# A change to a kernel

A Trainium2 kernel in Tile for eight cores. Each change is traced through the code before it is run; then its result is given, and at the end why.

## The inputs

From the reference program:

~~~python
kernel_name = 'mk_conv_preact_d2_conv_nchw8_9cf242'
_drawn_inputs = setup_float32
def setup_float32(seed: int = 0):
    np.random.seed(seed)
    _w = jnp.asarray
    def _rec_inputs():
        import jax
        import jax.numpy as jnp
        _gk = jax.random.key(0)
        x = -0.0001546 + 1 * jax.random.normal(jax.random.fold_in(_gk, 1), (8, 8, 1024, 1024), jnp.float32)
        return x
    x = _rec_inputs()
    def _L0_conv_setup():
        import jax, jax.numpy as jnp
        import numpy as np
        key = jax.random.key(0)
        k1, k2, k3 = jax.random.split(key, 3)
        x = jax.random.normal(k1, (16, 8, 1024, 1024), dtype=jnp.float32)
        weight = jax.random.normal(k2, (8, 8, 3, 3), dtype=jnp.float32) * 0.1
        bias = jax.random.normal(k3, (8,), dtype=jnp.float32) * 0.1
        return {'x': x, 'weight': weight, 'bias': bias}
    _L0_conv_all = _L0_conv_setup()
    _L0_conv_in = {k: v for k, v in _L0_conv_all.items() if k in ('weight', 'bias', )}
    del _L0_conv_all
    def _L1_conv_setup():
        import jax, jax.numpy as jnp
        import numpy as np
        import math
        B, C_IN, C_OUT = (32, 8, 8)
        H, W = (1024, 1024)
        KH, KW = (3, 3)
        STRIDE = 1
        PAD = 1
        key = jax.random.key(0)
        k1, k2, k3 = jax.random.split(key, 3)
        stdv = math.sqrt(1.0 / (C_IN * KH * KW))
        x = jax.random.normal(k1, (B, C_IN, H, W), dtype=jnp.float32)
        weight = jax.random.uniform(k2, (C_OUT, C_IN, KH, KW), dtype=jnp.float32, minval=-stdv, maxval=stdv)
        bias = jax.random.uniform(k3, (C_OUT,), dtype=jnp.float32, minval=-stdv, maxval=stdv)
        return {'input': x, 'weight': weight, 'bias': bias}
    _L1_conv_all = _L1_conv_setup()
    _L1_conv_in = {k: v for k, v in _L1_conv_all.items() if k in ('weight', 'bias', )}
    del _L1_conv_all
    return {
        "x": x,
        "L0_conv_weight": _L0_conv_in["weight"],
        "L0_conv_bias": _L0_conv_in["bias"],
        "L1_conv_weight": _L1_conv_in["weight"],
        "L1_conv_bias": _L1_conv_in["bias"],
    }
def setup_float32(seed=0):
    import zlib
    import numpy as np
    out = dict(_drawn_inputs(seed))
    spreads = {}
    factors = {}
    for name, (base, spread) in spreads.items():
        noise = np.random.default_rng([zlib.crc32(name.encode()), seed]).standard_normal(out[name].shape)
        drawn = base * np.exp(spread * noise) if base else spread * noise
        out[name] = jnp.asarray(drawn.astype(out[name].dtype))
    for name, factor in factors.items():
        out[name] = (out[name] * factor).astype(out[name].dtype)
    return out
def setup_inputs():
    return {k: jnp.asarray(v).astype(jnp.bfloat16) for k, v in setup_float32(0).items()}
~~~

## The kernel

This version passes the check below.

~~~python
import numpy as np
from concourse import mybir, bass
from concourse.libnrt import PhysicalAddress, get_dma_mask_from_physical, logical_to_physical_core_id
FP32 = mybir.dt.float32
BF16 = mybir.dt.bfloat16
ALU = mybir.AluOpType
ACTF = mybir.ActivationFunctionType
ENG = mybir.EngineType
NIMG, C, H, W = 8, 8, 1024, 1024
NBLK, RB = 11, 14
PITCH = W + 2
MAIN = RB * C
NARM = 512
EPS = 1e-5
SPACING = 145
TOP = {r: (SPACING * (r - 1) + 1) // 2 * 2 for r in range(1, 8)}
CUT = [0, 152, 294, 438, 584, 732, 878, 1024]
OWN = {r: (CUT[r - 1], CUT[r]) for r in range(1, 8)}
DEPTH = 7
SEQ = NIMG * NBLK
ACT_BLKS = (1, 3, 5, 7, 9)
DVE_BLKS = (0, 2, 4, 6, 8, 10)
ORDER = [1, 0] + list(range(2, NBLK))
FIRST = [1, 0, NBLK - 1] + list(range(2, NBLK - 1))
SPLIT = 7
NPC = 36
def input_shard_spec():
    return {}
def own_parts(rank, blk):
    lo, hi = OWN[rank]
    r0 = TOP[rank] + blk * RB
    a, b = max(lo, r0), min(hi, r0 + RB)
    return a, b, (a - r0) * C, (b - r0) * C
def store_order(i):
    order = []
    ranks = (1, 4, 5, 2, 3, 6, 7)
    if i == 0:
        free = {r: 0.0 for r in "LBA"}
        for k, b in enumerate(ORDER):
            for link, group in (("L", (1,)), ("B", (4, 5)), ("A", (2, 3, 6, 7))):
                size = sum(own_parts(r, b)[3] - own_parts(r, b)[2] for r in group) * 2.0 * PITCH
                free[link] = max(free[link], 1600.0 * k) + size / (434.0 if link == "L" else 216.0)
                order += [(free[link], ranks.index(r), r, k) for r in group]
    else:
        for r in ranks:
            rows = [own_parts(r, b)[1] - own_parts(r, b)[0] for b in ORDER]
            order += [(sum(rows[:k + 1]) / sum(rows), ranks.index(r), r, k) for k in range(NBLK)]
    return [(r, k) for _, _, r, k in sorted(order)]
def shared_consts():
    k = np.arange(128)
    row = np.where(k < 112, k // 8, np.where(k < 120, -1, 14))
    ch = k % 8
    rowmask = np.zeros((128, 3, RB), np.float32)
    for dy in range(3):
        for r in range(RB):
            rowmask[:, dy, r] = row == r + dy - 1
    ident = np.zeros((128, MAIN), np.float32)
    for m in range(MAIN):
        ident[m, m] = 1.0
    gsel = np.zeros((128, 128), np.float32)
    for g in range(4):
        gsel[g, :] = ch // 2 == g
    rep = np.zeros((128, 128), np.float32)
    for c in range(8):
        rep[c, :] = ch == c
    wide = np.concatenate([a.reshape(128, -1) for a in (rowmask, ident)], axis=1)
    return wide, np.concatenate([rep[0:8], gsel[0:8]], axis=1)
def core_consts():
    n = 2.0 * H * W
    pc = np.zeros((8, 128, NPC), np.float32)
    pc[:, :, 24:26] = 1.0
    for rank in TOP:
        for p in range(MAIN):
            g = (p % C) // 2
            own = [float(own_parts(rank, b)[2] <= p < own_parts(rank, b)[3]) for b in (0, NBLK - 1)]
            for seg, wt in enumerate((own[0], own[1], 3.0, NBLK - 5.0, len(DVE_BLKS) - 2.0, sum(own) + NBLK - 2.0)):
                pc[rank, p, seg * 4 + g] = wt * W / n
            pc[rank, p, 28 + g] = 1.0 / n
            pc[rank, p, 32 + g] = W / n
        if TOP[rank] == 0:
            pc[rank, 112:120, 24] = 0.0
        if TOP[rank] + NBLK * RB == H:
            pc[rank, 120:128, 25] = 0.0
    pc[:, :, 26:28] = 1.0 - pc[:, :, 24:26]
    return pc
def root_of(arm):
    rank = arm.logical % 8
    root = PhysicalAddress.from_phys(
        logical_to_physical_core_id(arm.logical - rank, arm.node_id_4, trn_type="TRN2"), node_id=arm.node_id_4)
    return rank, root
def kernel(tc, ins, outs):
    nc = tc.nc
    x, out = ins["x"], outs[0]
    pid = nc.partition_id()
    k = (pid + 6) % 7
    top = (k * SPACING + 1) // 2 * 2
    wide, few = shared_consts()
    wide_d = nc.inline_tensor(wide, name="wide_consts")
    few_d = nc.inline_tensor(few, name="few_consts")
    pc_d = nc.inline_tensor(core_consts(), name="core_consts")
    with tc.sbuf_pool(name="const", bufs=1) as cp, tc.sbuf_pool(name="img", bufs=1) as xp, \
            tc.sbuf_pool(name="landp", bufs=1) as lp:
        land = lp.tile([MAIN, 7, DEPTH, PITCH], BF16, name="land")
        T = [[cp.tile([4, 8, 2], FP32, name=f"T{w}_{i}") for i in range(NIMG)] for w in range(2)]
        XT = [xp.tile([128, NBLK, PITCH], BF16, name=f"X{j}") for j in range(4)]
        X = [XT[i % 4] for i in range(NIMG)]
        cst = cp.tile([128, wide.shape[1]], FP32, name="cst")
        fews = cp.tile([8, 256], FP32, name="fews")
        pcs = cp.tile([128, NPC], FP32, name="pcs")
        wt = [cp.tile([8, 73], BF16, name=f"wt{l}") for l in range(2)]
        zero = cp.tile([4, 2], FP32, name="zero")
        rowmask = cst[:, 0:42].rearrange("p (d r) -> p d r", d=3)
        ident = cst[:, 42:42 + MAIN]
        rep = fews[:, 0:128]
        gsel = fews[0:4, 128:256]
        G = pcs[0:MAIN, 0:24].rearrange("p (s g) -> p s g", s=6)
        def load(i):
            t = X[i]
            def block(b):
                nc.sync.dma_start(out=t[0:MAIN, b, 1:1 + W],
                                  in_=x[i, :, bass.ds(top + b * RB, RB), :].rearrange("c r w -> r c w"))
            for b in range(NBLK):
                block(b)
            nc.sync.dma_start(out=t[112:120, 0, 1:1 + W], in_=x[i, :, bass.ds((top + H - 1) % H, 1), :].rearrange("c r w -> c (r w)"))
            nc.sync.dma_start(out=t[112:120, 1:NBLK, 1:1 + W],
                              in_=x[i, :, bass.ds(top + RB - 1, 10 * RB), :].rearrange("c (b r) w -> c b r w", r=RB)[:, :, 0, :])
            nc.sync.dma_start(out=t[120:128, 0:NBLK - 1, 1:1 + W],
                              in_=x[i, :, bass.ds(top + RB, 10 * RB), :].rearrange("c (b r) w -> c b r w", r=RB)[:, :, 0, :])
            nc.sync.dma_start(out=t[120:128, NBLK - 1, 1:1 + W], in_=x[i, :, bass.ds((top + NBLK * RB) % H, 1), :].rearrange("c r w -> c (r w)"))
        nc.scalar.dma_start(out=fews[:], in_=few_d[:, :])
        nc.scalar.dma_start(out=cst[:], in_=wide_d[:, :])
        nc.gpsimd.dma_start(out=pcs[:], in_=pc_d[bass.ds(pid, 1), :, :].rearrange("o p f -> (o p) f"))
        for l in range(2):
            nc.gpsimd.dma_start(out=wt[l][:, 0:72].rearrange("i (o k) -> i o k", k=9), in_=ins[f"L{l}_conv_weight"].rearrange("o i h w -> i o (h w)"))
            nc.gpsimd.dma_start(out=wt[l][:, 72:73], in_=ins[f"L{l}_conv_bias"].rearrange("(c o) -> c o", o=1))
        load(0)
        nc.vector.memset(zero[:], 0.0)
        probe = cp.tile([4, 8, 2], FP32, name="probe")
        shared = [land[:], probe[:]] + [T[w][i][:] for w in range(2) for i in range(NIMG)]
        with tc.collective(replica_groups=[list(range(8))], shared_outs=shared, sems=3 * NIMG + 8 * DEPTH + 1) as cc:
            cc.wait_entry_barrier(synchronizes=shared)
            arr = cc.sems[2 * NIMG:2 * NIMG + 7 * DEPTH]
            cred = cc.sems[2 * NIMG + 7 * DEPTH:2 * NIMG + 8 * DEPTH]
            gone = cc.sems[2 * NIMG + 8 * DEPTH + 1:]
            def xchg(w, i, sl):
                return cc.remote_dma_broadcast_einops(T[w][i][:], sl[:], remote_sem=cc.sems[w * NIMG + i], repeat="R p f -> S p R f")
            def opening():
                inc = cc.remote_dma_broadcast_einops(probe[:], zero[:], remote_sem=cc.sems[2 * NIMG + 8 * DEPTH], repeat="R p f -> S p R f")
                cc.wait_inc(cc.sems[2 * NIMG + 8 * DEPTH], inc, acquire=[probe[:]])
            with tc.If(pid == 0) as cmp:
                opening()
                sink(tc, nc, cc, out, land, arr, cred, xchg, T, zero)
            with cmp.Else():
                with tc.sbuf_pool(name="small", bufs=3) as sp, tc.sbuf_pool(name="wconst", bufs=1) as wp, \
                        tc.psum_pool(name="pconv", bufs=3) as pp, tc.psum_pool(name="psm", bufs=2) as ps:
                    opening()
                    with tc.manual_schedule(engines={ENG.PE, ENG.DVE, ENG.Activation, ENG.Pool}):
                        worker(tc, nc, cc, locals())
def sink(tc, nc, cc, out, land, arr, cred, xchg, T, zero):
    for i in range(NIMG):
        for w in range(2):
            inc = xchg(w, i, zero)
            cc.wait_inc(cc.sems[w * NIMG + i], inc, acquire=[T[w][i][:]])
    for arm in tc.SwitchCoreId([ENG.Pool, ENG.SP, ENG.Activation], n=NARM):
        rank, root = root_of(arm)
        if rank:
            continue
        n = 0
        for i in range(NIMG):
            for r, k in store_order(i):
                b = ORDER[k]
                q = i * NBLK + k
                s = q % DEPTH
                phys = logical_to_physical_core_id(arm.logical + r, arm.node_id_4, trn_type="TRN2")
                m_in = get_dma_mask_from_physical(phys, root.phys)
                a0, a1, p0, p1 = own_parts(r, b)
                slot = land[p0:p1, r - 1, s, :]
                cc.wait_inc(arr[s * 7 + r - 1], bin(m_in).count("1"), acquire=[slot])
                eng = nc.sync if n % 2 == 0 else nc.scalar
                n += 1
                eng.dma_start(out=out[i, :, a0:a1, :].rearrange("c r w -> r c w"), in_=slot[:, 1:1 + W])
                if q + DEPTH < SEQ:
                    m_out = get_dma_mask_from_physical(root.phys, phys)
                    dst = PhysicalAddress.from_phys(phys, node_id=arm.node_id_4)
                    cc.remote_sem_update(cred[s], pid=dst.pnc, routing_id=dst.rid, dma_engine_mask=m_out & -m_out, release=[slot])
def worker(tc, nc, cc, env):
    cp, sp, wp, pp, ps = env["cp"], env["sp"], env["wp"], env["pp"], env["ps"]
    X, T, wt, pcs, land, G = (env[n] for n in ("X", "T", "wt", "pcs", "land", "G"))
    rowmask, gsel, rep, ident = (env[n] for n in ("rowmask", "gsel", "rep", "ident"))
    arr, cred, gone, load = env["arr"], env["cred"], env["gone"], env["load"]
    AX = mybir.AxisListType.X
    repb = wp.tile([8, 128], BF16, name="repb")
    junk = wp.tile([MAIN, W], BF16, name="junk")
    blank = wp.tile([128, 512], BF16, name="blank")
    one = wp.tile([128, 1], FP32, name="one")
    gb16 = wp.tile([MAIN, 4], BF16, name="gb16")
    sums = [wp.tile([4, 2], FP32, name=f"sums{j}") for j in range(2)]
    base, base_sum, bias_col, wexps = [], [], [], []
    ND, NA, NP = 2 * len(DVE_BLKS), len(ACT_BLKS), 2 * len(ACT_BLKS)
    def xchg(w, i, sl):
        inc = env["xchg"](w, i, sl)
        cc.wait_inc(cc.sems[w * NIMG + i], inc, acquire=[T[w][i][:]])
    def warm(n):
        d = ps.tile([128, 512], FP32, name="warm", tag="sm")
        for _ in range(n):
            nc.tensor.matmul(d[:], lhsT=blank[:, 0:128], rhs=blank[:], start=True, stop=True)
    def expand(l):
        wexp = ps.tile([128, 73], FP32, name="wexp", tag="sm")
        nc.tensor.matmul(wexp[:], lhsT=repb[:], rhs=wt[l][:], start=True, stop=True)
        we = wp.tile([128, 73], FP32, name=f"we{l}")
        nc.scalar.copy(out=we[:], in_=wexp[:])
        wexps.append(we)
    def build(l):
        w9 = wexps[l][:, 0:72].rearrange("p (o k) -> p o k", k=9)
        b_ = wp.tile([128, 3, RB, C], FP32, name=f"base{l}")
        tmp = wp.tile([128, 2, 3, RB, C], FP32, name="basetmp")
        bs = wp.tile([128, MAIN], FP32, name=f"bsum{l}")
        bf = b_[:].rearrange("p d r c -> p d (r c)")
        base.append(b_[:].rearrange("p d r c -> p (d r c)"))
        base_sum.append(bs)
        bias_col.append(wexps[l][0:MAIN, 72:73])
        def term(dy, dst):
            wv = w9[:, :, dy * 3:dy * 3 + 3].rearrange("p o d -> p d o")
            wv = wv.unsqueeze(2).to_broadcast([128, 3, RB, C])
            mv = rowmask[:, dy, :].unsqueeze(1).unsqueeze(3).to_broadcast([128, 3, RB, C])
            nc.gpsimd.tensor_tensor(out=dst, in0=wv, in1=mv, op=ALU.mult)
        def add(dst, a, b):
            nc.gpsimd.tensor_tensor(out=dst, in0=a, in1=b, op=ALU.add)
        yield term(0, b_[:])
        yield term(1, tmp[:, 0])
        yield term(2, tmp[:, 1])
        yield add(b_[:], b_[:], tmp[:, 0])
        yield add(b_[:], b_[:], tmp[:, 1])
        yield add(bs[:], bf[:, 0, :], bf[:, 1, :])
        yield add(bs[:], bs[:], bf[:, 2, :])
    def aggregate(A, s, bn, lo, hi):
        nc.vector.bn_aggr(out=A[:, s, 0:2], in_=bn[:, lo:hi, :].rearrange("p a b -> p (a b)"))
    def square(A, s):
        nc.vector.tensor_tensor(out=A[:, s, 2:3], in0=A[:, s, 0:1], in1=A[:, s, 0:1], op=ALU.mult)
    def accumulate(A, s):
        nc.vector.tensor_tensor(out=A[:, s, 1:2], in0=A[:, s, 1:2], in1=A[:, s, 2:3], op=ALU.add)
    class Stats1:
        def __init__(self, i):
            self.i = i
            self.bn = sp.tile([MAIN, 2 * len(DVE_BLKS), 6], FP32, name="bn1")
            self.A = sp.tile([MAIN, 3, 3], FP32, name="A1")
            self.B = sp.tile([MAIN, len(ACT_BLKS)], FP32, name="B1")
            self.total = sums[i % 2]
        def act(self, lo, hi):
            for j in range(lo, hi):
                nc.scalar.activation(out=junk[:], in_=X[self.i][0:MAIN, ACT_BLKS[j], 1:1 + W], func=ACTF.Square, scale=1.0 / 32.0,
                                     accum_out=self.B[:, j:j + 1])
        def pe(self, lo, hi):
            if lo == 0:
                self.acc = pp.tile([MAIN, W], FP32, name="acc")
            for j in range(lo, hi):
                nc.tensor.matmul(self.acc[0:4, 0:512], lhsT=gb16[:], rhs=X[self.i][0:MAIN, ACT_BLKS[j // 2], 1 + 512 * (j % 2):513 + 512 * (j % 2)],
                                 start=j == 0, stop=j == NP - 1)
        def reduce(self):
            nc.scalar.activation(out=junk[0:4, 0:512], in_=self.acc[0:4, 0:512], func=ACTF.Identity, accum_out=self.total[:, 0:1])
        def dve(self, lo, hi):
            last = 2 * len(DVE_BLKS) - 2
            for j in range(lo, hi):
                h = j % 2
                nc.vector.bn_stats(out=self.bn[:, j, :], in_=X[self.i][0:MAIN, DVE_BLKS[j // 2], 1 + 512 * h:513 + 512 * h])
                if j == last:
                    aggregate(self.A, 0, self.bn, 0, 2)
                    aggregate(self.A, 1, self.bn, 2, last)
            if hi == last + 2:
                square(self.A, slice(0, 2))
                aggregate(self.A, 2, self.bn, last, last + 2)
                accumulate(self.A, slice(0, 2))
        def finish(self):
            A, B = self.A, self.B
            square(A, slice(2, 3))
            pst = ps.tile([4, 2], FP32, name="pst1", tag="sm")
            mm = nc.tensor.matmul
            mm(pst[:], lhsT=ident[0:4, 0:4], rhs=self.total[:], start=True, stop=False)
            for j in range(len(ACT_BLKS)):
                mm(pst[:, 1:2], lhsT=pcs[0:MAIN, 32:36], rhs=B[:, j:j + 1], start=False, stop=False)
            mm(pst[:], lhsT=G[:, 0, :], rhs=A[:, 0, 0:2], start=False, stop=False)
            mm(pst[:], lhsT=G[:, 4, :], rhs=A[:, 1, 0:2], start=False, stop=False)
            mm(pst[:], lhsT=G[:, 1, :], rhs=A[:, 2, 0:2], start=False, stop=False)
            mm(pst[:, 1:2], lhsT=G[:, 1, :], rhs=A[:, 2, 2:3], start=False, stop=True)
            sl = sp.tile([4, 2], FP32, name="sl")
            nc.vector.tensor_copy(sl[:], pst[:])
            return sl
    class Norm:
        def __init__(self, w, i):
            self.w = w
            t = X[i]
            pb = ps.tile([128, 16], FP32, name="pb", tag="sm")
            nc.tensor.matmul(pb[:], lhsT=gsel, rhs=T[w][i][:].rearrange("p r s -> p (r s)"), start=True, stop=True)
            st = sp.tile([128, 2], FP32, name="st")
            nc.vector.tensor_reduce(out=st[:], in_=pb[:].rearrange("p (r s) -> p s r", s=2), axis=AX, op=ALU.add)
            mean = st[:, 0:1]
            v = sp.tile([128, 5], FP32, name="v")
            nc.vector.tensor_scalar(out=v[:, 1:2], in0=st[:, 1:2], scalar1=EPS, scalar2=None, op0=ALU.add)
            nc.vector.scalar_tensor_tensor(out=v[:, 0:1], in0=mean, scalar=mean, in1=st[:, 1:2], op0=ALU.mult, op1=ALU.min)
            std, rstd = v[:, 2:3], v[:, 3:4]
            nc.scalar.activation(out=std, in_=v[:, 0:1], func=ACTF.Sqrt, bias=v[:, 1:2], scale=-1.0)
            ad = sp.tile([128, 2], FP32, name="ad")
            nc.vector.tensor_scalar(out=ad[:], in0=pcs[:, 26:28], scalar1=mean, scalar2=None, op0=ALU.mult)
            nc.vector.reciprocal(out=rstd, in_=std)
            def pads(lo, hi):
                nc.vector.tensor_copy(t[:, lo:hi, 0:PITCH:PITCH - 1], mean.unsqueeze(2).to_broadcast([128, hi - lo, 2]))
            def edge(e):
                rows = t[96:128, e * (NBLK - 1), 1:1 + W]
                nc.vector.tensor_scalar(out=rows, in0=rows, scalar1=pcs[96:128, 24 + e:25 + e], scalar2=ad[96:128, e:e + 1],
                                        op0=ALU.mult, op1=ALU.add)
            pads(0, SPLIT - 2)
            self.wsc = sp.tile([128, 3, MAIN], BF16, name="wsc")
            b3 = base[w].rearrange("p (a b) -> p a b", a=3)
            nc.vector.tensor_scalar(out=self.wsc[:, 0, :], in0=b3[:, 0, :], scalar1=rstd, scalar2=None, op0=ALU.mult)
            nc.vector.scalar_tensor_tensor(out=self.wsc[:, 1, :], in0=b3[:, 1, :], scalar=rstd, in1=ident, op0=ALU.mult, op1=ALU.add)
            nc.vector.tensor_tensor(out=v[:, 4:5], in0=mean, in1=rstd, op=ALU.mult)
            nc.vector.tensor_scalar(out=self.wsc[:, 2, :], in0=b3[:, 2, :], scalar1=rstd, scalar2=None, op0=ALU.mult)
            self.mr = v[:, 4:5]
            self.bias = None
            edge(0)
            pads(SPLIT - 2, NBLK)
            self.late = lambda: edge(1)
        def finish(self):
            pbias = ps.tile([MAIN, 1], FP32, name="pbias", tag="sm")
            nc.tensor.matmul(pbias[:], lhsT=base_sum[self.w][:], rhs=self.mr, start=True, stop=True)
            self.b2 = sp.tile([MAIN, 2], FP32, name="bias")
            self.bias = self.b2[:, 0:1]
            nc.vector.tensor_tensor(out=self.bias, in0=bias_col[self.w], in1=pbias[:], op=ALU.subtract)
            self.late()
    def conv(i, b, nm, bn=None, split=0):
        t = X[i]
        acc = pp.tile([MAIN, W], FP32, name="acc")
        part = [acc[:, 0:512], acc[:, 512:W]]
        if split:
            tail = ps.tile([MAIN, 512], FP32, name="tail", tag="sm")
            part[1] = tail[:]
        def mms(h):
            for d in range(3):
                nc.tensor.matmul(part[h], lhsT=nm.wsc[:, d, :], rhs=t[:, b, 512 * h + d:512 * h + d + 512],
                                 start=d == 0, stop=d == 2)
        def stat(h):
            if bn is not None:
                nc.vector.bn_stats(out=bn[:, 2 * b + h, :], in_=part[h])
        def evac(lo, hi, src):
            nc.scalar.activation(out=t[0:MAIN, b, 1 + lo:1 + hi], in_=src, func=ACTF.Identity, bias=nm.bias, scale=1.0)
        mms(0)
        if nm.bias is None:
            nm.finish()
        if split:
            stat(0)
            mms(1)
            stat(1)
            evac(0, 512, part[0])
            evac(512, W, part[1])
        else:
            mms(1)
            stat(0)
            stat(1)
            evac(0, W, acc[:])
    def conv1(i, nm, extra, fill):
        bn = sp.tile([MAIN, 2 * NBLK, 6], FP32, name="bn2")
        A = sp.tile([MAIN, 4, 3], FP32, name="A2")
        gb = sp.tile([MAIN, 16], FP32, name="gb")
        last = NBLK - 1
        for k, b in enumerate(FIRST):
            conv(i, b, nm, bn, int(k == last))
            for step in extra.get(k, ()):
                step()
            if k == 1:
                nc.vector.tensor_scalar(out=gb[:], in0=pcs[0:MAIN, 0:16], scalar1=nm.bias, scalar2=2.0, op0=ALU.mult, op1=ALU.mult)
                nc.vector.tensor_tensor(out=nm.b2[:, 1:2], in0=nm.bias, in1=nm.bias, op=ALU.mult)
            if k == 3:
                aggregate(A, 0, bn, 0, 2)
            if k == 4:
                aggregate(A, 2, bn, 2 * last, 2 * last + 2)
            if k == last - 3:
                aggregate(A, 1, bn, 2, 2 * last - 6)
                halo(i, 0)
            if k == last - 2:
                square(A, slice(0, 3))
                accumulate(A, slice(0, 3))
        fill()
        aggregate(A, 3, bn, 2 * last - 6, 2 * last)
        square(A, slice(3, 4))
        pst = ps.tile([4, 2], FP32, name="pst2", tag="sm")
        mm = nc.tensor.matmul
        mm(pst[:], lhsT=G[:, 5, :], rhs=nm.b2[:], start=True, stop=False)
        for s, g in ((0, 0), (1, 3), (2, 1), (3, 2)):
            mm(pst[:, 1:2], lhsT=gb[:, 4 * g:4 * g + 4], rhs=A[:, s, 0:1], start=False, stop=False)
            mm(pst[:], lhsT=G[:, g, :], rhs=A[:, s, 0:2], start=False, stop=False)
        mm(pst[:, 1:2], lhsT=G[:, 2, :], rhs=A[:, 3, 2:3], start=False, stop=True)
        sl = sp.tile([4, 2], FP32, name="sl")
        nc.vector.tensor_copy(sl[:], pst[:])
        return sl
    def halo(i, part):
        t = X[i]
        top, bot = ((1, SPLIT - 1), (0, SPLIT - 2)) if part == 0 else ((SPLIT - 1, NBLK), (SPLIT - 2, NBLK - 1))
        nc.sync.dma_start(out=t[112:120, top[0]:top[1], 1:1 + W], in_=t[104:112, top[0] - 1:top[1] - 1, 1:1 + W])
        nc.sync.dma_start(out=t[120:128, bot[0]:bot[1], 1:1 + W], in_=t[0:8, bot[0] + 1:bot[1] + 1, 1:1 + W])
    def send(i, places):
        for arm in tc.SwitchCoreId([ENG.Pool], n=NARM):
            rank, root = root_of(arm)
            if not rank:
                continue
            mask = get_dma_mask_from_physical(arm.pa.phys, root.phys)
            lanes = bin(mask).count("1")
            for k in places:
                if k == 0 and i:
                    cc.wait_inc(gone[i - 1], lanes * NBLK, acquire_for_writing=[X[i - 1][:]], block_collective=True)
                if k == NBLK:
                    cc.wait_inc(gone[i], lanes * NBLK, block_collective=True)
                    continue
                b = ORDER[k]
                q = i * NBLK + k
                s = q % DEPTH
                if q >= DEPTH:
                    cc.wait_inc(cred[s], 1, block_collective=True)
                _, _, p0, p1 = own_parts(rank, b)
                cc.remote_dma(land[p0:p1, rank - 1, s, :], X[i][p0:p1, b, :], remote_sem=arr[s * 7 + rank - 1], local_sem=gone[i],
                              pid=root.pnc, routing_id=root.rid, dma_engine_mask=mask)
    nc.vector.memset(one[:], 1.0)
    nc.scalar.activation(out=one[:], in_=one[:], func=ACTF.Sqrt)
    nc.vector.memset(blank[:], 0.0)
    for j in range(2):
        nc.vector.memset(sums[j][:], 0.0)
    nc.vector.tensor_copy(repb[:], rep)
    s1 = Stats1(0)
    s1.dve(0, 3)
    s1.act(0, 2)
    warm(12)
    expand(0)
    expand(1)
    for _ in build(0):
        pass
    nc.vector.tensor_copy(gb16[:], pcs[0:MAIN, 28:32])
    s1.dve(3, ND)
    s1.act(2, NA)
    s1.pe(0, 6)
    warm(2)
    s1.pe(6, 8)
    warm(2)
    s1.pe(8, NP)
    s1.reduce()
    warm(3)
    xchg(0, 0, s1.finish())
    load(1)
    load(2)
    for _ in build(1):
        pass
    warm(4)
    n1 = Norm(0, 0)
    warm(4)
    s1 = Stats1(1)
    extra = {2: [lambda: s1.dve(0, 1)], 3: [lambda: s1.act(0, 1)], 4: [lambda: s1.dve(1, 2)], 6: [lambda: s1.act(1, 2)]}
    sl2 = conv1(0, n1, extra, lambda: s1.pe(0, 4))
    halo(0, 1)
    xchg(1, 0, sl2)
    load(3)
    for i in range(NIMG):
        nxt, ahead = i + 1 < NIMG, i + 2 < NIMG
        if i == 0:
            s1.act(2, 3)
            s1.dve(2, 4)
            s1.pe(4, NP)
            s1.reduce()
        elif ahead:
            s1.pe(4, NP)
        else:
            warm(4)
        n2 = Norm(1, i)
        warm(4)
        if i == 0:
            for k in range(0, 2):
                conv(i, ORDER[k], n2)
            send(i, range(0, 2))
            s1.dve(4, ND)
            s1.act(3, 4)
            conv(i, ORDER[2], n2)
            s1.act(4, NA)
            for k in range(3, 5):
                conv(i, ORDER[k], n2)
            xchg(0, 1, s1.finish())
            s1 = Stats1(2)
            s1.dve(0, ND)
            for k in range(5, NBLK):
                conv(i, ORDER[k], n2)
                if k in (5, 6, 8):
                    s1.act((5, 6, 8).index(k), (5, 6, 8).index(k) + 1)
                if k == 8:
                    n1 = Norm(0, 1)
            send(i, range(2, NBLK))
        else:
            for k in range(NBLK):
                conv(i, ORDER[k], n2)
                if i == 1 and k == 0:
                    s1.reduce()
                    xchg(0, 2, s1.finish())
                    s1 = Stats1(3)
                if ahead and i > 1 and k == 1:
                    s1.reduce()
                if ahead and k:
                    s1.dve(*((k - 1, k) if k < NBLK - 1 else (k - 1, ND)))
                    if 2 <= k < 2 + NA:
                        s1.act(k - 2, k - 1)
                if nxt and k == 7:
                    n1 = Norm(0, i + 1)
            if i == 1:
                s1.pe(0, NP)
                s1.reduce()
            send(i, range(0, NBLK))
            if i + 3 < NIMG:
                load(i + 3)
        if nxt:
            extra = {2: [lambda: s1.act(3, 4)], 5: [lambda: s1.act(4, 5)]} if i == 0 else {}
            later = Stats1(i + 3) if i and i + 3 < NIMG else None
            filler = s1 if i == 0 else later
            sl2 = conv1(i + 1, n1, extra, (lambda: filler.pe(0, 4)) if filler else (lambda: warm(4)))
            halo(i + 1, 1)
            xchg(1, i + 1, sl2)
            if i:
                if ahead:
                    xchg(0, i + 2, s1.finish())
                s1 = later
    send(NIMG - 1, [NBLK])
~~~

## The check

Each version is built for the chip and then run in the instruction-level simulator with its race detector on. The run must end, and the outputs must be finite and agree with the reference within bounds. A version can fail by a data race, a semaphore race, a deadlock, NaN or inf, wrong values, a read of memory that it has not written, or a refusal by the build. The simulator fills memory that was never written with NaN and refuses most reads of bytes that still belong to an earlier tile. Tile gives a tile its slot at its first write; tiles of one tag take their slots in the order in which the code first writes them, while other ready work may be reordered; a deadlock over slots is found when the kernel is built. The race detector takes semaphore waits and drains, with what follows from them, as order. Queue order serves between TensorE's matmuls and transposes, except in the row-tile case below; on another engine it does not order a compute instruction's write after an earlier compute instruction's read, whatever the distance. It also counts as data races, when nothing orders them, two engines on one PSUM bank and 32-partition quadrant, reads included; two matmuls from different row tiles of one tiling mode into one bank and quadrant; and two Pool instructions in which different Q7 cores both read or both write the same 16 partitions, the cores being counted from each operand's start partition. A wait on an engine's compute instruction covers its earlier compute instructions. Most reads of SBUF or PSUM bytes last written under another tensor's name are refused, padding included.

## Change 1, to the kernel above

~~~diff
--- before.py
+++ after.py
@@ -16,7 +16,7 @@
 TOP = {r: (SPACING * (r - 1) + 1) // 2 * 2 for r in range(1, 8)}
 CUT = [0, 152, 294, 438, 584, 732, 878, 1024]
 OWN = {r: (CUT[r - 1], CUT[r]) for r in range(1, 8)}
-DEPTH = 7
+DEPTH = 5
 SEQ = NIMG * NBLK
 ACT_BLKS = (1, 3, 5, 7, 9)
 DVE_BLKS = (0, 2, 4, 6, 8, 10)
@@ -137,16 +137,15 @@
         nc.vector.memset(zero[:], 0.0)
         probe = cp.tile([4, 8, 2], FP32, name="probe")
         shared = [land[:], probe[:]] + [T[w][i][:] for w in range(2) for i in range(NIMG)]
-        with tc.collective(replica_groups=[list(range(8))], shared_outs=shared, sems=3 * NIMG + 8 * DEPTH + 1) as cc:
+        with tc.collective(replica_groups=[list(range(8))], shared_outs=shared, sems=2 * NIMG + 7 * DEPTH + 3) as cc:
             cc.wait_entry_barrier(synchronizes=shared)
             arr = cc.sems[2 * NIMG:2 * NIMG + 7 * DEPTH]
-            cred = cc.sems[2 * NIMG + 7 * DEPTH:2 * NIMG + 8 * DEPTH]
-            gone = cc.sems[2 * NIMG + 8 * DEPTH + 1:]
+            cred, gone, ready = cc.sems[2 * NIMG + 7 * DEPTH:]
             def xchg(w, i, sl):
                 return cc.remote_dma_broadcast_einops(T[w][i][:], sl[:], remote_sem=cc.sems[w * NIMG + i], repeat="R p f -> S p R f")
             def opening():
-                inc = cc.remote_dma_broadcast_einops(probe[:], zero[:], remote_sem=cc.sems[2 * NIMG + 8 * DEPTH], repeat="R p f -> S p R f")
-                cc.wait_inc(cc.sems[2 * NIMG + 8 * DEPTH], inc, acquire=[probe[:]])
+                inc = cc.remote_dma_broadcast_einops(probe[:], zero[:], remote_sem=ready, repeat="R p f -> S p R f")
+                cc.wait_inc(ready, inc, acquire=[probe[:]])
             with tc.If(pid == 0) as cmp:
                 opening()
                 sink(tc, nc, cc, out, land, arr, cred, xchg, T, zero)
@@ -182,7 +181,7 @@
                 if q + DEPTH < SEQ:
                     m_out = get_dma_mask_from_physical(root.phys, phys)
                     dst = PhysicalAddress.from_phys(phys, node_id=arm.node_id_4)
-                    cc.remote_sem_update(cred[s], pid=dst.pnc, routing_id=dst.rid, dma_engine_mask=m_out & -m_out, release=[slot])
+                    cc.remote_sem_update(cred, pid=dst.pnc, routing_id=dst.rid, dma_engine_mask=m_out & -m_out, release=[slot])
 def worker(tc, nc, cc, env):
     cp, sp, wp, pp, ps = env["cp"], env["sp"], env["wp"], env["pp"], env["ps"]
     X, T, wt, pcs, land, G = (env[n] for n in ("X", "T", "wt", "pcs", "land", "G"))
@@ -406,17 +405,17 @@
             lanes = bin(mask).count("1")
             for k in places:
                 if k == 0 and i:
-                    cc.wait_inc(gone[i - 1], lanes * NBLK, acquire_for_writing=[X[i - 1][:]], block_collective=True)
+                    cc.wait_inc(gone, lanes * NBLK, acquire_for_writing=[X[i - 1][:]], block_collective=True)
                 if k == NBLK:
-                    cc.wait_inc(gone[i], lanes * NBLK, block_collective=True)
+                    cc.wait_inc(gone, lanes * NBLK, block_collective=True)
                     continue
                 b = ORDER[k]
                 q = i * NBLK + k
                 s = q % DEPTH
                 if q >= DEPTH:
-                    cc.wait_inc(cred[s], 1, block_collective=True)
+                    cc.wait_inc(cred, 1, block_collective=True)
                 _, _, p0, p1 = own_parts(rank, b)
-                cc.remote_dma(land[p0:p1, rank - 1, s, :], X[i][p0:p1, b, :], remote_sem=arr[s * 7 + rank - 1], local_sem=gone[i],
+                cc.remote_dma(land[p0:p1, rank - 1, s, :], X[i][p0:p1, b, :], remote_sem=arr[s * 7 + rank - 1], local_sem=gone,
                               pid=root.pnc, routing_id=root.rid, dma_engine_mask=mask)
     nc.vector.memset(one[:], 1.0)
     nc.scalar.activation(out=one[:], in_=one[:], func=ACTF.Sqrt)
@@ -474,15 +473,13 @@
                 conv(i, ORDER[k], n2)
             send(i, range(0, 2))
             s1.dve(4, ND)
-            s1.act(3, 4)
-            conv(i, ORDER[2], n2)
-            s1.act(4, NA)
-            for k in range(3, 5):
+            s1.act(3, NA)
+            for k in range(2, 4):
                 conv(i, ORDER[k], n2)
             xchg(0, 1, s1.finish())
             s1 = Stats1(2)
             s1.dve(0, ND)
-            for k in range(5, NBLK):
+            for k in range(4, NBLK):
                 conv(i, ORDER[k], n2)
                 if k in (5, 6, 8):
                     s1.act((5, 6, 8).index(k), (5, 6, 8).index(k) + 1)
@@ -499,7 +496,8 @@
                 if ahead and i > 1 and k == 1:
                     s1.reduce()
                 if ahead and k:
-                    s1.dve(*((k - 1, k) if k < NBLK - 1 else (k - 1, ND)))
+                    if 2 * k <= ND:
+                        s1.dve(2 * k - 2, 2 * k)
                     if 2 <= k < 2 + NA:
                         s1.act(k - 2, k - 1)
                 if nxt and k == 7:
~~~

### Trace

1. Hunks in order.
 - `DEPTH` goes from 7 to 5, so `land` is [112, 7, 5, 1026] and slots are q % 5.
 - The semaphore count becomes 2*8 + 35 + 3 = 54. `cred`, `gone` and `ready` become single semaphores, and `opening` uses `ready`.
 - In `sink`, `remote_sem_update(cred[s], ...)` becomes `remote_sem_update(cred, ...)`.
 - In `send`, three waits and `local_sem` move to the single `gone` and `cred`.
 - Image 0 regroups `s1.act(3, NA)`, convolutions 2 to 3, `s1.finish()`, then convolutions 4 to 10.
 - In later images `s1.dve` runs two halves at a time for k = 1 to 6.

2. Space and indices. `land` per partition falls from 7*7*1026*2 = 100548 bytes to 7*5*1026*2 = 71820, so SBUF use shrinks. `arr` is sems[16:51], 35 entries, with largest index 4*7 + 6 = 34. The tail `cc.sems[51:]` holds 3 entries for three names. No name of the old layout is left: `sink` still takes `arr, cred`, and `worker` reads `env["cred"]`, `env["gone"]`.

3. `opening`. `ready` gets the eight probe broadcasts once and is waited on once, with the increment that the broadcast returns. Index 53 serves nothing else, so it stands.

4. `s1.dve` in later images. ND = 12 and last = 10. k = 1 gives (0, 2), k = 2 gives (2, 4), k = 6 gives (10, 12); k = 7 is skipped by `if 2 * k <= ND`. At j = 10 segments 0 and 1 are aggregated from bn 0:10, all written by k = 5. After j = 11, `hi == last + 2` squares segments 0 and 1, aggregates segment 2 and accumulates. All twelve halves are covered once. Could the earlier read precede its data? For i = 1 the image is 3, loaded by `load(3)` before the loop. For i = 2 it is image 4, loaded at the end of i = 1, after `send(1, ...)` waited for image 0's X to leave. Reads follow under the same tile name.

5. Image 0. `s1.dve(4, ND)` and `s1.act(3, NA)` finish B and A before `s1.finish()`; `reduce` ran before `n2`. The loops `range(0, 2)`, `range(2, 4)` and `range(4, NBLK)` cover 0 to 10 once. The act calls at k = 5, 6, 8 still cover 0 to 2 of the new Stats1(2). The `sm` tile `pst1` now comes after convolution 3 instead of 4. It is written and read back at once by `tensor_copy`, so neither of the two slots is held open.

6. Deadlock from fewer slots? A worker sends q = 0 to 4 freely, and q = 5 needs credit 0. `store_order` is increasing in k for each rank, so when the sink waits for (r, q), blocks 0 to q-1 of that rank have been handled and credit q-5 is issued. The exchanges lie after q = 1 (`xchg(0, 1)`), after q = 10 (`xchg(1, 1)`), and so on; none lies between q = 4 and q = 6, so the first blocked send moves past no exchange. The sink's own exchange waits stand first in its code and their placement by the scheduler is not printed, but the old depth also needed credits inside image 0 before `xchg(1, 1)`. No cycle is found.

7. `gone`. Image 0 sends 11 blocks, each adding `lanes`. At image 1, k = 0, the wait asks for 11*lanes before any send of image 1 is issued. All 11*lanes must be present, since no other increment exists yet. Image 7 closes with k == NBLK. Every increment on `gone` is waited for in full before the next is issued, so sharing adds no ambiguity.

8. `arr`. Slot s of rank r is sent again only after its credit, and the credit is released after the sink consumed the slot. One semaphore per slot and rank stays, so two transfers never count on one `arr` at once, provided each credit names the right slot.

9. `cred`. In the old code `cred[s]` had at most one increment outstanding: the next credit for slot s needs a further send to s, which follows the wait. Now the sink stores q = 0 on one of SP or ACT and some later block of the rank possibly on the other, and issues `cc.remote_sem_update(cred, ..., release=[slot])` for each. Before the worker reaches q = 5, credits 0 to 4 may all be issued or in flight on one semaphore. The worker's wait at q = 5 asks for one increment, q = 6 for one more.

10. Question: must credit 0 be the first to arrive? The update for slot 1 waits on slot 1's store; nothing printed makes it wait until the update for slot 0 has landed. Both go through one DMA engine, the lowest bit of `m_out`. On its page about DMA, the Trainium skill says a semaphore increment is a strongly ordered write that lands after earlier writes of that SDMA engine, across queues. On the chip that favours order, if the updates are issued in slot order. The same page warns against two in-flight DMAs sharing one semaphore, asking for one semaphore per in-flight slot, though its stated mechanism is engines finishing independently, which a one-engine update avoids.

11. Issue order in the sink: it is not under `manual_schedule`, so ready work may be reordered. Stores alternate on SP and ACT and finish independently. Whether updates on one semaphore stay in code order is not printed. If slot 1's credit came first, the worker would overwrite slot 0 while its store still read it.

12. The detector takes waits and drains, with what follows from them, as order; queue order of DMA work is not in that list. Increments 0 and 1 on `cred` have no wait between them, so the wait at q = 5 can be met by either. That is a wait that different increments can meet, and the old layout ruled it out slot by slot.

13. Weighing. Stats regrouping, space, `ready` and `gone` close. The one open place is the shared `cred`: up to five unacknowledged remote increments against waits of one each. A semaphore race reported there is the forecast. The counterweight is the single-engine mask, which may be credited as order; then nothing else found would stop a pass.

Verdict before the run: it fails with a semaphore race (chance of passing: 42 in 100).

### Result

The version failed with a semaphore race.

~~~text
concourse.bass_interp.WorkerRaceCondition: Worker process crashed during simulation: 2 (exit code 1), 3 (exit code 1), 6 (exit code 1), 7 (exit code 1)
Worker 2 raised bass_rust.SemaphoreRace: Pool (I-117762) waits for semaphore $152 collective_51_88 >= 1, which can be met by core 0 (I-203) (incremented it to 1) and also by core 0 (I-215) (incremented it to 3): on hardware the wait may pass after either.
(The other workers' errors are in this exception's `raised`, and on stderr.)
~~~

## Trying a fix

Steps 9 to 12 found it: on worker 2, Pool's `cred` wait (>= 1) can be met by core 0's I-203 or I-215. Each slot needs its own credit. Shared `gone` likely slips too: arms pad to the largest `lanes` total while the next image's sends add to it.

~~~diff
--- before.py
+++ after.py
@@ -138,8 +138,9 @@
         probe = cp.tile([4, 8, 2], FP32, name="probe")
         shared = [land[:], probe[:]] + [T[w][i][:] for w in range(2) for i in range(NIMG)]
-        with tc.collective(replica_groups=[list(range(8))], shared_outs=shared, sems=2 * NIMG + 7 * DEPTH + 3) as cc:
+        with tc.collective(replica_groups=[list(range(8))], shared_outs=shared, sems=3 * NIMG + 8 * DEPTH + 1) as cc:
             cc.wait_entry_barrier(synchronizes=shared)
             arr = cc.sems[2 * NIMG:2 * NIMG + 7 * DEPTH]
-            cred, gone, ready = cc.sems[2 * NIMG + 7 * DEPTH:]
+            cred = cc.sems[2 * NIMG + 7 * DEPTH:2 * NIMG + 8 * DEPTH]
+            *gone, ready = cc.sems[2 * NIMG + 8 * DEPTH:]
             def xchg(w, i, sl):
                 return cc.remote_dma_broadcast_einops(T[w][i][:], sl[:], remote_sem=cc.sems[w * NIMG + i], repeat="R p f -> S p R f")
@@ -182,5 +183,5 @@
                     m_out = get_dma_mask_from_physical(root.phys, phys)
                     dst = PhysicalAddress.from_phys(phys, node_id=arm.node_id_4)
-                    cc.remote_sem_update(cred, pid=dst.pnc, routing_id=dst.rid, dma_engine_mask=m_out & -m_out, release=[slot])
+                    cc.remote_sem_update(cred[s], pid=dst.pnc, routing_id=dst.rid, dma_engine_mask=m_out & -m_out, release=[slot])
 def worker(tc, nc, cc, env):
     cp, sp, wp, pp, ps = env["cp"], env["sp"], env["wp"], env["pp"], env["ps"]
@@ -406,7 +407,7 @@
             for k in places:
                 if k == 0 and i:
-                    cc.wait_inc(gone, lanes * NBLK, acquire_for_writing=[X[i - 1][:]], block_collective=True)
+                    cc.wait_inc(gone[i - 1], lanes * NBLK, acquire_for_writing=[X[i - 1][:]], block_collective=True)
                 if k == NBLK:
-                    cc.wait_inc(gone, lanes * NBLK, block_collective=True)
+                    cc.wait_inc(gone[i], lanes * NBLK, block_collective=True)
                     continue
                 b = ORDER[k]
@@ -414,7 +415,7 @@
                 s = q % DEPTH
                 if q >= DEPTH:
-                    cc.wait_inc(cred, 1, block_collective=True)
+                    cc.wait_inc(cred[s], 1, block_collective=True)
                 _, _, p0, p1 = own_parts(rank, b)
-                cc.remote_dma(land[p0:p1, rank - 1, s, :], X[i][p0:p1, b, :], remote_sem=arr[s * 7 + rank - 1], local_sem=gone,
+                cc.remote_dma(land[p0:p1, rank - 1, s, :], X[i][p0:p1, b, :], remote_sem=arr[s * 7 + rank - 1], local_sem=gone[i],
                               pid=root.pnc, routing_id=root.rid, dma_engine_mask=mask)
     nc.vector.memset(one[:], 1.0)
~~~

A second credit for one slot needs a send that follows the wait for the first, so each wait on `cred[s]` has one candidate. Per-image `gone` keeps join padding away from later sends. The layout takes 16 + 35 + 5 + 8 + 1 = 65 semaphores, below the original 81, and `ready` stays separate. Depth 5 and the regrouped statistics remain; a hidden fault in them is the remaining, small risk. Chance of passing: 88 in 100.

The patched version passed the check.

The pass confirms that the race on `cred` is gone with one credit per slot; the patched version was not run on a chip. The patch cures it and gives up the merging of `cred` and `gone`: 65 semaphores instead of 54, while depth 5, the separate `ready` and the regrouped statistics stay. Splitting `gone` was a guess, called likely: no message names it, `lanes` per arm is not printed, and no run tested it alone.

## Why change 1 failed

The rule behind the message: a wait for at least a count that two increments can meet is a semaphore race, unless the uncounted one is ordered after the wait or after the increments that the wait counted.

Before the change, `cred[s]` kept to it at any depth. A second credit on one slot needs a further send there, and the wait on the first credit, with `block_collective=True`, runs as a Pool wait that holds that send back.

On a chip, if the updates are issued in slot order, nothing printed shows harm: each credit leaves through one DMA engine (`m_out & -m_out`) and follows its own slot's store.

The trace in hindsight. The forecast was right, and by the true cause. Steps 9 and 12 decided it. The last sentence of step 7 holds only for the eleven sends of an image taken together, since no wait on `gone` stands between them. It also leaves out the join, which pads `gone` wherever arms announce different totals. The doubt in step 6 over the sink's own exchange waits falls away: a `cc.wait_inc` without `block_collective` holds no engine, and the sink touches no waited-for `T` tile again.

Step 12 took increments 0 and 1 as its example; the message names those that reached 1 and 3. Step 10's counterweight, the single DMA engine, did not count as order for the detector. Step 11 rested on unprinted lines, the issue order of the sink's updates, and its overwrite of slot 0 is not run. Step 7's closing of the shared `gone` is not tested on its own, since the patched version splits that too.

To carry over. When per-slot credit semaphores are merged into one, look at each wait and at the increments that it does not count: one that is ordered neither after the wait nor after the increments that the wait counted is reported as a semaphore race.
